# A change to a kernel

A Trainium2 kernel in raw Bass. Each change is traced through the code before it is run; then its result is given, and at the end why.

## The inputs

From the reference program:

~~~python
kernel_name = 'mk_adaln_d1_jaxref_r4_5c3852'
~~~

The reference program's inputs, by name, type and shape:

~~~text
L0_attn_x: float32 [2, 4096, 256]
L0_attn_time_maa_x: float32 [256]
L0_attn_time_maa: float32 [4, 1, 1, 256]
L0_attn_maa_w1: float32 [128, 256]
L0_attn_maa_w2: float32 [4, 32, 256]
L0_attn_decay_w1: float32 [64, 256]
L0_attn_decay_w2: float32 [64, 256]
L0_attn_aaa_w1: float32 [16, 256]
L0_attn_aaa_w2: float32 [16, 256]
L0_attn_kkk_w1: float32 [16, 256]
L0_attn_kkk_w2: float32 [16, 256]
L0_attn_gate_w1: float32 [128, 256]
L0_attn_gate_w2: float32 [128, 256]
L0_attn_ma_w1: float32 [16, 256]
L0_attn_ma_w2: float32 [16, 256]
L0_attn_mk_w1: float32 [16, 256]
L0_attn_mk_w2: float32 [16, 256]
L0_attn_time_decay: float32 [256]
L0_attn_time_faaaa: float32 [256]
L0_attn_time_aaaaa: float32 [256]
L0_attn_time_misc_a: float32 [256]
L0_attn_time_misc_k: float32 [256]
L0_attn_Wr: float32 [256, 256]
L0_attn_Wk: float32 [256, 256]
L0_attn_Wv: float32 [256, 256]
L0_attn_Wo: float32 [256, 256]
L0_attn_ln_w: float32 [256]
L0_attn_ln_b: float32 [256]
L0_ffn_wqkv: float32 [2, 256, 1536]
L0_ffn_q_scale: float32 [2, 64]
L0_ffn_k_scale: float32 [2, 64]
L0_ffn_wo: float32 [2, 512, 256]
L0_ffn_ln_g: float32 [2, 256]
L0_ffn_ln_b: float32 [2, 256]
L0_ffn_w1: float32 [2, 256, 1364]
L0_ffn_b1: float32 [2, 1364]
L0_ffn_w2: float32 [2, 682, 256]
L0_ffn_b2: float32 [2, 256]
L0_c: float32 [2, 256]
L0_wmod: float32 [256, 1536]
~~~

## The kernel

This version passes the check below. Parts that the changes do not touch are left out, as marked.

~~~python
import math
import concourse.bass as bass
from concourse import mybir
from contextlib import ExitStack
F32 = mybir.dt.float32
BF16 = mybir.dt.bfloat16
ALU = mybir.AluOpType
ACT = mybir.ActivationFunctionType
AX = mybir.AxisListType
P = 128
NB = 2
C = 256
CC = C // P
HS = 16
CH = 16
NCH = P // CH
# ... lines 17 to 43 left out
        self.sem, self.step, self.ahead = sem, step, ahead
    def after(self, unit, back=0):
        return (unit + (self.ahead + 1 - back)) * self.step
def signals(nc, ctx, names, streams, tag, ahead=START):
    out = {}
    for item in names.split():
        name, _, step = item.partition(":")
        made = [Signal(ctx.enter_context(nc.semaphore(f"{tag}_{name}{b}")), int(step or 1), ahead) for b in range(streams)]
        out[name] = made
    return out
def start_signals(nc, plain, *tables):
    with nc.Block() as block:
        @block.gpsimd
        def _(pool):
            for sem in plain:
                pool.sem_clear(sem)
            for table in tables:
                for made in table.values():
                    for s in made:
                        pool.sem_clear(s.sem)
                        pool.sem_inc(s.sem, s.ahead * s.step)
def setup_stage(nc, persist, a):
    modc, rows, constant = persist["modc"], persist["rows"], persist["const"]
    with ExitStack() as ctx:
        sb = lambda n, s, d=F32: ctx.enter_context(nc.sbuf_tensor(n, s, d))
        sem = lambda n: ctx.enter_context(nc.semaphore(n))
# ... lines 70 to 82 left out
        pm = ctx.enter_context(nc.psum_tensor("pmod", [P, 512], F32))
        pr = [ctx.enter_context(nc.psum_tensor(f"prow{k}", [P, 512], F32)) for k in range(2)]
# ... lines 85 to 151 left out
def mix_stage(nc, persist, a, T):
# ... lines 153 to 155 left out
    with ExitStack() as ctx:
        sb = lambda n, s, d=F32: [ctx.enter_context(nc.sbuf_tensor(f"{n}{b}", s, d)) for b in range(NB)]
        wp = ctx.enter_context(nc.sbuf_tensor("mixw", [P, ncols], F32))
        ones16 = ctx.enter_context(nc.sbuf_tensor("ones16", [P, P], F32))
        bonus = ctx.enter_context(nc.sbuf_tensor("bonus", [P, CC, P], F32))
        resets = ctx.enter_context(nc.sbuf_tensor("resets", [P, CC * P], F32))
# ... lines 162 to 170 left out
        gam, gami, gamp = (sb(n, full) for n in ("gam", "gami", "gamp"))
        kkn, aa, ba, m1, pq, kf, k2, k3, rk3 = (sb(n, full) for n in ("kkn", "aa", "ba", "m1", "pq", "kf", "k2", "k3", "rk3"))
        cm = sb("cm", [P, NCH, 2, CC, 2, CH])
        bk = sb("bk", [P, 2, CC, P])
# ... lines 175 to 177 left out
        pause = ctx.enter_context(nc.sbuf_tensor("pause", [P, NB], F32))
        bank = [[ctx.enter_context(nc.psum_tensor(f"mx{n}{b}", [P, 512], F32)) for n in "ABCD"] for b in range(NB)]
        S = signals(nc, ctx, "x_in:16 stats mean_var ln_var rstd xn xT carry h xx mix lo lo_tanh pm01 pm23 tm01 tm23 xm01 xm23 hidden rk_ps v_ps "
                    "hidden_sb rk_sb v_sb da_ps mm_ps g_ps kk_ps zb gates g_sb kk sq norm_ps clamped ln_norm inv_norm "
                    "abs_z exp_z ln_z min_z log_sig sig mk wm ek cum cprev gam gami gamp kkn a_t q_t aa ba b_t m1 pq kf "
                    "k2 k3 k_t rk3 rk_ps2 rkv gl vT_ps vT bkT_ps bkT bk_cm stored:48 t_stored:128", NB, "mx")
        s_w, s_c = ctx.enter_context(nc.semaphore("mx_w")), ctx.enter_context(nc.semaphore("mx_c"))
        start_signals(nc, (s_w, s_c), S)
# ... lines 186 to 188 left out
        chunks = lambda t: t.rearrange("p g (c t) -> p c g t", t=CH)
        by_head = lambda t, x: t[:, :, x].rearrange("t h g i -> t g h i")
        vc = lambda name, c: vec[:, VECS.index(name), c:c + 1]
        with nc.Block() as block:
            @block.sync
            def _(sp):
# ... lines 195 to 201 left out
                def window(i, more):
                    for b in range(NB):
                        sp.wait_ge(S["a_t"][b].sem, S["a_t"][b].after(i))
                        sp.wait_ge(S["q_t"][b].sem, S["q_t"][b].after(i))
                        sp.wait_ge(S["bk_cm"][b].sem, S["bk_cm"][b].after(i))
                        sp.dma_start(a["cm"][bass.ds(i, 1), :, :, :, b].rearrange("o p c x g y t -> (o p) (c x) (g y t)"),
                                     cm[b][:].rearrange("p c x g y t -> p (c x) (g y t)")).then_inc(S["stored"][b].sem, 16)
# ... lines 209 to 233 left out
            def _(dve):
                def window(i, more):
# ... lines 236 to 247 left out
                        dve.wait_ge(S["v_ps"][b].sem, S["v_ps"][b].after(i, 1))
                        nc.vector.tensor_tensor(xm[b][:, 2:4], tm[b][:, 2:4], h[b][:, :, 1:P + 1].unsqueeze(1).broadcast_to([P, 2, CC, P]),
                                                ALU.add).then_inc(S["xm23"][b].sem, 1)
                    for b in range(NB):
                        dve.wait_ge(S["kk_ps"][b].sem, S["kk_ps"][b].after(i))
                        dve.wait_ge(S["rk_sb"][b].sem, S["rk_sb"][b].after(i))
                        nc.vector.tensor_tensor(kk[b][:], bank[b][0][:, 0:C].rearrange("p (c t) -> p c t", c=CC), k[b][:],
                                                ALU.add).then_inc(S["kk"][b].sem, 1)
                    for b in range(NB):
                        dve.wait_ge(S["zb"][b].sem, S["zb"][b].after(i))
                        nc.vector.tensor_scalar(nm[b][:], zb[b][:], 0.0, None, ALU.min).then_inc(S["min_z"][b].sem, 1)
                        dve.wait_ge(S["gates"][b].sem, S["gates"][b].after(i))
                        nc.vector.tensor_scalar(mkp[b][:], tmk[b][:], 0.5, 0.5, ALU.mult, ALU.add).then_inc(S["mk"][b].sem, 1)
                        nc.vector.tensor_scalar(aa[b][:], ta[b][:], -0.5, -0.5, ALU.mult, ALU.add).then_inc(S["aa"][b].sem, 1)
                        nc.vector.tensor_scalar(m1[b][:], tma[b][:], -1.0, None, ALU.add).then_inc(S["m1"][b].sem, 1)
                        dve.wait_ge(S["norm_ps"][b].sem, S["norm_ps"][b].after(i))
                        nc.vector.tensor_scalar(nn[b][:], bank[b][0][:, C:2 * C].rearrange("p (c t) -> p c t", c=CC), 1e-24, None,
                                                ALU.max).then_inc(S["clamped"][b].sem, 1)
                        dve.wait_ge(S["m1"][b].sem, S["m1"][b].after(i))
                        nc.vector.scalar_tensor_tensor(out=pq[b][:], in0=ta[b][:], scalar=-1.0, in1=m1[b][:], op0=ALU.add,
                                                       op1=ALU.mult).then_inc(S["pq"][b].sem, 1)
                    if more:
                        for b in range(NB):
                            dve.wait_ge(S["x_in"][b].sem, S["x_in"][b].after(i + 1))
                            nc.vector.bn_stats(st[b][:], xt[b][:]).then_inc(S["stats"][b].sem, 1)
                    if more:
                        for b in range(NB):
                            dve.wait_ge(S["stats"][b].sem, S["stats"][b].after(i + 1))
                            dve.wait_ge(S["ln_var"][b].sem, S["ln_var"][b].after(i + 1, 1))
                            nc.vector.memset(pause[:, b:b + 1], 0.0)
                            nc.vector.bn_aggr(mv[b][:], st[b][:]).then_inc(S["mean_var"][b].sem, 1)
                    for b in range(NB):
                        dve.wait_ge(S["ln_z"][b].sem, S["ln_z"][b].after(i))
                        dve.wait_ge(S["min_z"][b].sem, S["min_z"][b].after(i))
                        nc.vector.tensor_tensor(L1[b][:], nm[b][:], lz[b][:], ALU.subtract).then_inc(S["log_sig"][b].sem, 1)
                        dve.wait_ge(S["pq"][b].sem, S["pq"][b].after(i))
                        nc.vector.tensor_scalar(kf[b][:], pq[b][:], -0.25, 1.0, ALU.mult, ALU.add).then_inc(S["kf"][b].sem, 1)
                    for b in range(NB):
                        dve.wait_ge(S["mk"][b].sem, S["mk"][b].after(i))
                        dve.wait_ge(S["log_sig"][b].sem, S["log_sig"][b].after(i))
                        nc.vector.scalar_tensor_tensor(out=wm[b][:], in0=L1[b][:], scalar=-0.5, in1=mkp[b][:], op0=ALU.add,
                                                       op1=ALU.mult).then_inc(S["wm"][b].sem, 1)
                        dve.wait_ge(S["kf"][b].sem, S["kf"][b].after(i))
                        nc.vector.tensor_tensor(k2[b][:], k[b][:], kf[b][:], ALU.mult).then_inc(S["k2"][b].sem, 1)
                    if more:
                        for b in range(NB):
                            dve.wait_ge(S["rstd"][b].sem, S["rstd"][b].after(i + 1))
                            dve.wait_ge(S["xT"][b].sem, S["xT"][b].after(i + 1, 1))
                            nc.vector.tensor_scalar(xn[b][:], xt[b][:], mv[b][:, 0:1], rstd[b][:], ALU.subtract, ALU.mult
                                                    ).then_inc(S["xn"][b].sem, 1)
                    for b in range(NB):
                        dve.wait_ge(S["sig"][b].sem, S["sig"][b].after(i))
                        nc.vector.tensor_tensor_scan(flat(cum[b]), resets[:], flat(sg[b]), 0.0, ALU.mult, ALU.add
                                                     ).then_inc(S["cum"][b].sem, 1)
                    for b in range(NB):
                        dve.wait_ge(S["inv_norm"][b].sem, S["inv_norm"][b].after(i))
                        nc.vector.tensor_tensor(kkn[b][:], kk[b][:], rn[b][:], ALU.mult).then_inc(S["kkn"][b].sem, 1)
                        dve.wait_ge(S["k2"][b].sem, S["k2"][b].after(i))
                        dve.wait_ge(S["ek"][b].sem, S["ek"][b].after(i))
                        nc.vector.tensor_tensor(k3[b][:], k2[b][:], ek[b][:], ALU.mult).then_inc(S["k3"][b].sem, 1)
                    if more:
                        for b in range(NB):
                            dve.wait_ge(S["h"][b].sem, S["h"][b].after(i + 1))
                            nc.vector.tensor_tensor(xx[b][:], h[b][:, :, 0:P], h[b][:, :, 1:P + 1], ALU.subtract
                                                    ).then_inc(S["xx"][b].sem, 1)
                    if more:
                        for b in range(NB):
                            dve.wait_ge(S["xx"][b].sem, S["xx"][b].after(i + 1))
                            dve.wait_ge(S["lo"][b].sem, S["lo"][b].after(i + 1, 1))
                            for c in range(CC):
                                last = nc.vector.scalar_tensor_tensor(out=mix[b][:, c, :], in0=xx[b][:, c, :], scalar=vc("maa_x", c),
                                                                      in1=h[b][:, c, 1:P + 1], op0=ALU.mult, op1=ALU.add)
                            last.then_inc(S["mix"][b].sem, 1)
                    for b in range(NB):
                        dve.wait_ge(S["stored"][b].sem, S["stored"][b].after(i, 1))
                        dve.wait_ge(S["kkn"][b].sem, S["kkn"][b].after(i))
                        dve.wait_ge(S["gamp"][b].sem, S["gamp"][b].after(i))
                        dve.wait_ge(S["bkT_ps"][b].sem, S["bkT_ps"][b].after(i, 1))
# ... lines 326 to 332 stand in the diff
                    for b in range(NB):
                        dve.wait_ge(S["rk_ps2"][b].sem, S["rk_ps2"][b].after(i))
                        nc.vector.tensor_tensor(gr[b][:, 1], bank[b][1][:, 0:C].rearrange("p (c t) -> p c t", c=CC), v[b][:],
                                                ALU.mult).then_inc(S["rkv"][b].sem, 1)
                dve.wait_ge(s_w, 48)
                for b in range(NB):
                    nc.vector.memset(h[b][:], 0.0)
                for c in range(CC):
                    last = nc.vector.tensor_scalar(bonus[:, c, :], ones16[:], vc("faaaa", c), None, ALU.mult)
                last.then_inc(s_c, 1)
                for b in range(NB):
                    dve.wait_ge(S["x_in"][b].sem, S["x_in"][b].after(0))
                    nc.vector.bn_stats(st[b][:], xt[b][:]).then_inc(S["stats"][b].sem, 1)
                for b in range(NB):
                    dve.wait_ge(S["stats"][b].sem, S["stats"][b].after(0))
                    dve.wait_ge(S["ln_var"][b].sem, S["ln_var"][b].after(0, 1))
                    nc.vector.memset(pause[:, b:b + 1], 0.0)
                    nc.vector.bn_aggr(mv[b][:], st[b][:]).then_inc(S["mean_var"][b].sem, 1)
                for b in range(NB):
                    dve.wait_ge(S["rstd"][b].sem, S["rstd"][b].after(0))
                    dve.wait_ge(S["xT"][b].sem, S["xT"][b].after(0, 1))
                    nc.vector.tensor_scalar(xn[b][:], xt[b][:], mv[b][:, 0:1], rstd[b][:], ALU.subtract, ALU.mult
                                            ).then_inc(S["xn"][b].sem, 1)
                for b in range(NB):
                    dve.wait_ge(S["h"][b].sem, S["h"][b].after(0))
                    nc.vector.tensor_tensor(xx[b][:], h[b][:, :, 0:P], h[b][:, :, 1:P + 1], ALU.subtract
                                            ).then_inc(S["xx"][b].sem, 1)
                for b in range(NB):
                    dve.wait_ge(S["xx"][b].sem, S["xx"][b].after(0))
                    dve.wait_ge(S["lo"][b].sem, S["lo"][b].after(0, 1))
                    for c in range(CC):
                        last = nc.vector.scalar_tensor_tensor(out=mix[b][:, c, :], in0=xx[b][:, c, :], scalar=vc("maa_x", c),
                                                              in1=h[b][:, c, 1:P + 1], op0=ALU.mult, op1=ALU.add)
                    last.then_inc(S["mix"][b].sem, 1)
                with dve.Fori(0, NW - 1) as i:
                    window(i, True)
                window(NW - 1, False)
            @block.gpsimd
            def _(pool):
                with pool.Fori(0, NW) as i:
                    for b in range(NB):
                        pool.wait_ge(S["tm01"][b].sem, S["tm01"][b].after(i))
                        pool.wait_ge(S["v_ps"][b].sem, S["v_ps"][b].after(i, 1))
                        nc.gpsimd.tensor_tensor(xm[b][:, 0:2], tm[b][:, 0:2], h[b][:, :, 1:P + 1].unsqueeze(1).broadcast_to([P, 2, CC, P]),
                                                ALU.add).then_inc(S["xm01"][b].sem, 1)
                    for b in range(NB):
                        pool.wait_ge(S["cum"][b].sem, S["cum"][b].after(i))
                        nc.gpsimd.tensor_tensor(cprev[b][:], cum[b][:], sg[b][:], ALU.subtract).then_inc(S["cprev"][b].sem, 1)
                    for b in range(NB):
                        pool.wait_ge(S["kkn"][b].sem, S["kkn"][b].after(i))
                        pool.wait_ge(S["aa"][b].sem, S["aa"][b].after(i))
                        nc.gpsimd.tensor_tensor(ba[b][:], kkn[b][:], aa[b][:], ALU.mult).then_inc(S["ba"][b].sem, 1)
                        pool.wait_ge(S["k3"][b].sem, S["k3"][b].after(i))
                        nc.gpsimd.tensor_tensor(rk3[b][:], r[b][:], k3[b][:], ALU.mult).then_inc(S["rk3"][b].sem, 1)
                        pool.wait_ge(S["gam"][b].sem, S["gam"][b].after(i))
                        pool.wait_ge(S["stored"][b].sem, S["stored"][b].after(i, 1))
                        nc.gpsimd.tensor_tensor(cm[b][:, :, 0, :, 1, :], chunks(r[b][:]), chunks(gam[b][:]), ALU.mult).then_inc(S["q_t"][b].sem, 1)
# ... lines 390 to 399 stand in the diff
                    for b in range(NB):
                        act.wait_ge(S["lo"][b].sem, S["lo"][b].after(i))
                        act.wait_ge(S["pm23"][b].sem, S["pm23"][b].after(i, 1))
                        nc.scalar.activation(lot[b][:], bank[b][0][:, 0:P], ACT.Tanh).then_inc(S["lo_tanh"][b].sem, 1)
                def window(i, more):
                    for b in range(NB):
                        act.wait_ge(S["hidden"][b].sem, S["hidden"][b].after(i))
                        act.wait_ge(S["kk_ps"][b].sem, S["kk_ps"][b].after(i, 1))
                        act.wait_ge(S["g_ps"][b].sem, S["g_ps"][b].after(i, 1))
                        nc.scalar.activation(th_w[b][0:64, :], bank[b][1][0:64, 0:P], ACT.Tanh)
                        nc.scalar.copy(th_w[b][64:128, :], bank[b][1][64:128, 0:P])
                        nc.scalar.activation(th_g[b][:], bank[b][1][:, P:2 * P], ACT.Tanh)
                        nc.scalar.activation(th_k[b][0:64, :], bank[b][1][0:64, 2 * P:3 * P], ACT.Tanh)
                        nc.scalar.copy(th_k[b][64:128, :], bank[b][1][64:128, 2 * P:3 * P]).then_inc(S["hidden_sb"][b].sem, 1)
                        act.wait_ge(S["rk_ps"][b].sem, S["rk_ps"][b].after(i))
                        act.wait_ge(S["q_t"][b].sem, S["q_t"][b].after(i, 1))
                        act.wait_ge(S["k2"][b].sem, S["k2"][b].after(i, 1))
                        nc.scalar.copy(flat(r[b]), bank[b][0][:, 0:C])
                        nc.scalar.copy(flat(k[b]), bank[b][0][:, C:2 * C]).then_inc(S["rk_sb"][b].sem, 1)
                        act.wait_ge(S["v_ps"][b].sem, S["v_ps"][b].after(i))
                        act.wait_ge(S["rkv"][b].sem, S["rkv"][b].after(i, 1))
                        nc.scalar.copy(flat(v[b]), bank[b][2][:, 0:C]).then_inc(S["v_sb"][b].sem, 1)
                    for b in range(NB):
                        act.wait_ge(S["da_ps"][b].sem, S["da_ps"][b].after(i))
                        act.wait_ge(S["pq"][b].sem, S["pq"][b].after(i, 1))
                        act.wait_ge(S["aa"][b].sem, S["aa"][b].after(i, 1))
                        act.wait_ge(S["abs_z"][b].sem, S["abs_z"][b].after(i, 1))
                        for c in range(CC):
                            last = nc.scalar.activation(zb[b][:, c, :], bank[b][3][:, c * P:(c + 1) * P], ACT.Identity, bias=vc("decay", c))
                        last.then_inc(S["zb"][b].sem, 1)
                        for c in range(CC):
                            nc.scalar.activation(ta[b][:, c, :], bank[b][3][:, C + c * P:C + (c + 1) * P], ACT.Tanh, scale=0.5,
                                                 bias=half[:, 0, c:c + 1])
                        act.wait_ge(S["mm_ps"][b].sem, S["mm_ps"][b].after(i))
                        for c in range(CC):
                            nc.scalar.activation(tma[b][:, c, :], bank[b][1][:, c * P:(c + 1) * P], ACT.Tanh, scale=0.5,
                                                 bias=half[:, 1, c:c + 1])
                        for c in range(CC):
                            last = nc.scalar.activation(tmk[b][:, c, :], bank[b][1][:, C + c * P:C + (c + 1) * P], ACT.Tanh, scale=0.5,
                                                        bias=half[:, 2, c:c + 1])
                        last.then_inc(S["gates"][b].sem, 1)
                    act.preload_act_table_set(LN_EXP)
                    for b in range(NB):
                        act.wait_ge(S["kk"][b].sem, S["kk"][b].after(i))
                        nc.scalar.activation(sq[b][:], kk[b][:], ACT.Square).then_inc(S["sq"][b].sem, 1)
                        act.wait_ge(S["g_ps"][b].sem, S["g_ps"][b].after(i))
                        act.wait_ge(S["stored"][b].sem, S["stored"][b].after(i, 1))
                        nc.scalar.copy(gr[b][:, 0].rearrange("p c t -> p (c t)"), bank[b][2][:, 0:C]).then_inc(S["g_sb"][b].sem, 1)
                        act.wait_ge(S["vT_ps"][b].sem, S["vT_ps"][b].after(i))
                        act.wait_ge(S["t_stored"][b].sem, S["t_stored"][b].after(i, 1))
                        nc.scalar.copy(by_head(vt[b], 0), bank[b][2][:, C:2 * C].rearrange("t (g h i) -> t g h i", g=CC, h=HP)).then_inc(S["vT"][b].sem, 1)
                        act.wait_ge(S["zb"][b].sem, S["zb"][b].after(i))
                        nc.scalar.activation(az[b][:], zb[b][:], ACT.Abs).then_inc(S["abs_z"][b].sem, 1)
                    if more:
                        for b in range(NB):
                            act.wait_ge(S["mean_var"][b].sem, S["mean_var"][b].after(i + 1))
                            nc.scalar.activation(lnv[b][:], mv[b][:, 1:2], ACT.Ln, bias=const[:, 0:1]).then_inc(S["ln_var"][b].sem, 1)
                            act.wait_ge(S["ln_var"][b].sem, S["ln_var"][b].after(i + 1))
                            act.wait_ge(S["xn"][b].sem, S["xn"][b].after(i + 1, 1))
                            nc.scalar.activation(rstd[b][:], lnv[b][:], ACT.Exp, scale=-0.5).then_inc(S["rstd"][b].sem, 1)
                    for b in range(NB):
                        act.wait_ge(S["abs_z"][b].sem, S["abs_z"][b].after(i))
                        nc.scalar.activation(ez[b][:], az[b][:], ACT.Exp, scale=-1.0).then_inc(S["exp_z"][b].sem, 1)
                    for b in range(NB):
                        act.wait_ge(S["exp_z"][b].sem, S["exp_z"][b].after(i))
                        nc.scalar.activation(lz[b][:], ez[b][:], ACT.Ln, bias=const[:, 1:2]).then_inc(S["ln_z"][b].sem, 1)
                    for b in range(NB):
                        act.wait_ge(S["clamped"][b].sem, S["clamped"][b].after(i))
                        nc.scalar.activation(az[b][:], nn[b][:], ACT.Ln, scale=LNSCALE).then_inc(S["ln_norm"][b].sem, 1)
                        act.wait_ge(S["log_sig"][b].sem, S["log_sig"][b].after(i))
                        nc.scalar.activation(sg[b][:], L1[b][:], ACT.Exp).then_inc(S["sig"][b].sem, 1)
                    for b in range(NB):
                        act.wait_ge(S["ln_norm"][b].sem, S["ln_norm"][b].after(i))
                        nc.scalar.activation(rn[b][:], az[b][:], ACT.Exp, scale=-0.5, bias=const[:, 2:3]).then_inc(S["inv_norm"][b].sem, 1)
                        act.wait_ge(S["wm"][b].sem, S["wm"][b].after(i))
                        nc.scalar.activation(ek[b][:], wm[b][:], ACT.Exp).then_inc(S["ek"][b].sem, 1)
                    if more:
                        for b in range(NB):
# ... lines 478 to 487 left out
                    for b in range(NB):
# ... lines 489 to 491 left out
                        nc.scalar.activation(gami[b][:], cum[b][:], ACT.Exp, scale=KAPPA).then_inc(S["gami"][b].sem, 1)
# ... lines 493 to 525 left out
            def _(pe):
# ... lines 527 to 545 left out
                def window(i, more):
# ... lines 547 to 604 left out
                        for b in range(NB):
                            pe.wait_ge(S["mix"][b].sem, S["mix"][b].after(i + 1))
                            project(bank[b][0][:, 0:P], "maa1", 0, P, mix[b]).then_inc(S["lo"][b].sem, 1)
                    for b in range(NB):
                        A, B, Cb, D = bank[b]
                        pe.wait_ge(S["rk3"][b].sem, S["rk3"][b].after(i))
                        pe.wait_ge(S["gates"][b].sem, S["gates"][b].after(i))
                        for c in range(CC):
                            last = mm(B[:, c * P:(c + 1) * P], bonus[:, c, :], rk3[b][:, c, :], start=True, stop=True)
                        last.then_inc(S["rk_ps2"][b].sem, 1)
                    if more:
                        mixtures(i + 1)
                    for b in range(NB):
                        A, B, Cb, D = bank[b]
                        pe.wait_ge(S["b_t"][b].sem, S["b_t"][b].after(i))
                        pe.wait_ge(S["k_t"][b].sem, S["k_t"][b].after(i))
                        pe.wait_ge(S["clamped"][b].sem, S["clamped"][b].after(i))
                        pe.wait_ge(S["rkv"][b].sem, S["rkv"][b].after(i))
                        for g in range(CC):
                            nc.tensor.transpose(A[:, C + g * P:C + (g + 1) * P], bk[b][:, 0, g], ident[:])
                        for g in range(CC):
                            last = nc.tensor.transpose(B[:, C + g * P:C + (g + 1) * P], bk[b][:, 1, g], ident[:])
                        last.then_inc(S["bkT_ps"][b].sem, 1)
                pe.wait_ge(s_w, 48)
                pe.wait_ge(s_c, 1)
                for b in range(NB):
                    A, B, Cb, D = bank[b]
                    pe.wait_ge(S["xn"][b].sem, S["xn"][b].after(0))
                    pe.wait_ge(S["clamped"][b].sem, S["clamped"][b].after(0, 1))
                    pe.wait_ge(S["kk"][b].sem, S["kk"][b].after(0, 1))
                    for c in range(CC):
                        last = nc.tensor.transpose(A[:, c * P:(c + 1) * P], xn[b][:, c * P:(c + 1) * P], ident[:])
                    last.then_inc(S["xT"][b].sem, 1)
                for b in range(NB):
                    pe.wait_ge(S["mix"][b].sem, S["mix"][b].after(0))
                    project(bank[b][0][:, 0:P], "maa1", 0, P, mix[b]).then_inc(S["lo"][b].sem, 1)
                mixtures(0)
                with pe.Fori(0, NW - 1) as i:
                    window(i, True)
                window(NW - 1, False)
def scan_stage(nc, persist, a, T):
    NU = 2 * (T // P)
    UC = NCH // 2
    BG = NB * CC
    LEAD = 4
    const, ident = persist["const"], persist["ident"]
    with ExitStack() as ctx:
        sb = lambda n, s: ctx.enter_context(nc.sbuf_tensor("sc_" + n, s, F32))
        early = sb("early", [P, UC, 2, NB, CC, 2, CH])
        late = [sb(f"late{k}", [P, UC, NB, CC, 2, CH]) for k in range(2)]
        tok = [sb(f"tok{k}", [P, UC, NB, 2, CC, HS]) for k in range(2)]
        gl = [sb(f"gl{k}", [P, NB, CC, UC]) for k in range(2)]
        v = [sb(f"v{c}", [P, NB, CC, HS]) for c in range(UC)]
        bx, kx = ([sb(f"{n}{k}", [P, BG, HQ, CH]) for k in range(2)] for n in ("bx", "kx"))
        ax, qx, bT, kT = ([sb(f"{n}{c}", [P, BG, HQ, CH]) for c in range(UC)] for n in ("ax", "qx", "bT", "kT"))
        att = [sb(f"att{k}", [P, UC, BG, 4, CH]) for k in range(2)]
        part = [sb(f"part{k}", [P, UC, BG, 4, CH]) for k in range(2)]
        tt = [sb(f"tt{k}", [P, UC, BG, CH]) for k in range(2)]
        d_ak, d_t, d_qb, d_qk = ([sb(f"{n}{k}", [P, BG, HQ, CH]) for k in range(2)] for n in ("d_ak", "d_t", "d_qb", "d_qk"))
        prob = [sb(f"prob{k}", [P, CH, CH]) for k in range(2)]
        sol = [sb(f"sol{k}", [P, CH, CH]) for k in range(2)]
        step_ = sb("step", [P, CH * CH])
        causal, headmask, eye = sb("causal", [P, 2, CH]), sb("headmask", [P, HQ]), sb("eye", [P, CH, CH])
        state = [sb(f"state{k}", [P, BG, HS]) for k in range(2)]
        p_sb, sa_sb, s_sum = sb("p", [P, BG, HS]), sb("sa", [P, BG, HS]), sb("ssum", [P, BG, HS])
        y = [sb(f"y{k}", [P, UC, BG, HS]) for k in range(2)]
        dev, ysq = (sb(n, [P, UC * BG, HS]) for n in ("dev", "ysq"))
        yn = sb("yn", [P, CC, NCH, NB, HS])
        mean, mean16, var, lnv, rs = (sb(n, [P, UC * BG]) for n in ("mean", "mean16", "var", "lnv", "rs"))
        ps = lambda n: ctx.enter_context(nc.psum_tensor("sc_" + n, [P, 512], F32))
        P_ps, SA_ps, S_ps = (ps(n) for n in ("P", "SA", "S"))
        Y_ps, AB_ps = ([ps(f"{n}{k}") for k in range(2)] for n in ("Y", "AB"))
        first16 = lambda bank: bank[:].rearrange("p (q r i) -> p q r i", q=BG, i=HS)[:, :, 0, :]
        S = signals(nc, ctx, "bk_x ab_ps att_sb ax_x kT_x d_ak d_t d_qk d_qb p_ps p_sb sa_ps sa_sb s_ps s_sum s_sb y_ps y_sb",
                    1, "sc", ahead=LEAD)
        S = {k_: v_[0] for k_, v_ in S.items()}
        slot = signals(nc, ctx, "early_in:16 v_in:16", UC, "sl")
        Hf = signals(nc, ctx, "late_in:32 gl_in:16 part_in:16 tt_in:16 att_out:16 part_out:16 prob_in:16 solved inv_out:16 "
# ... lines 683 to 690 stand in the diff
        def first_chunk(w, k):
            return w * NCH + k * UC
        def bg(t):
            return t.rearrange("p b g i -> p (b g) i")
        def halfwise(engine, unit):
            unit(0, 0)
            unit(0, 1)
            unit(1, 0)
            with engine.Fori(1, NU // 2 - 3) as i:
                unit(i, 1)
                unit(i + 1, 0)
            for u in range(NU - 5, NU):
                unit(u // 2, u % 2)
        def exists(w, k, units):
            return not isinstance(w, int) or 2 * w + k + units < NU
        with nc.Block() as block:
            @block.sync
            def _(sp):
                sp.dma_start(causal[:], a["causal"]).then_inc(s_c, 16)
                sp.dma_start(headmask[:], a["headmask"]).then_inc(s_c, 16)
                sp.dma_start(eye[:], a["eye16"][:, 0]).then_inc(s_c, 16)
                def freed(name, n):
                    if not isinstance(n, int) or n >= 0:
                        sp.wait_ge(S[name].sem, S[name].after(n))
                def load_early(w, k, c):
                    sp.wait_ge(S["ab_ps"].sem, S["ab_ps"].after(first_chunk(w, k) + c, UC))
                    sp.dma_start(early[:, c].rearrange("p x b g y t -> p (x b g y t)"),
                                 a["cm"][bass.ds(w, 1), :, k * UC + c].rearrange("o p x b g y t -> (o p) (x b g y t)")
# ... lines 719 to 724 stand in the diff
                def load_late(w, k):
                    freed("kT_x", first_chunk(w, k) - 1 - UC)
                    sp.dma_start(late[k][:].rearrange("p c b g y t -> p c (b g y t)"),
                                 a["cm"][bass.ds(w, 1), :, k * UC:(k + 1) * UC, 0].rearrange("o p c b g y t -> (o p) c (b g y t)")
                                 ).then_inc(Hf["late_in"][k].sem, 16)
                    sp.dma_start(tok[k][:].rearrange("p c b x g i -> p (c b) (x g i)"),
                                 a["tok"][bass.ds(w, 1), :, k * UC:(k + 1) * UC, :, 1:3].rearrange("o p c b x g i -> (o p) (c b) (x g i)")
                                 ).then_inc(Hf["late_in"][k].sem, 16)
                def load_gl(w, k):
                    freed("s_sb", first_chunk(w, k) - 1 - UC)
                    sp.dma_start(gl[k][:].rearrange("p b g c -> p (b g) c"),
                                 a["gl"][bass.ds(w, 1), :, :, :, k * UC:(k + 1) * UC].rearrange("o p b g c -> (o p) (b g) c")
                                 ).then_inc(Hf["gl_in"][k].sem, 16)
                def load_part(w, k):
                    sp.wait_ge(Hf["part_out"][k].sem, Hf["part_out"][k].after(w))
                    for name in ("d_ak", "d_qk", "d_qb"):
                        freed(name, first_chunk(w, k) - 1 - UC)
                    sp.dma_start(part[k][:].rearrange("p c q z t -> p (c q z t)"),
                                 a["part"][bass.ds(w * 2 + k, 1)].rearrange("o p n -> (o p) n")).then_inc(Hf["part_in"][k].sem, 16)
                def pose(w, k):
                    u = bass.ds(w * 2 + k, 1)
                    sp.wait_ge(S["att_sb"].sem, S["att_sb"].after(first_chunk(w, k) + UC - 1))
                    sp.dma_start(a["att"][u].rearrange("o (c q) h m t -> (o h m) c q t", c=UC), att[k][:, :, :, 0, :]
                                 ).then_inc(Hf["att_out"][k].sem, 16)
                    sp.dma_start(a["part"][u].rearrange("o p n -> (o p) n"), att[k][:].rearrange("p c q z t -> p (c q z t)")
                                 ).then_inc(Hf["part_out"][k].sem, 16)
                def load_problem(w, k):
                    sp.wait_ge(Hf["att_out"][k].sem, Hf["att_out"][k].after(w))
                    sp.wait_ge(Hf["solved"][k].sem, Hf["solved"][k].after(w, 1))
                    sp.dma_start(prob[k][:], a["att"][bass.ds(w * 2 + k, 1)].rearrange("o q h m t -> (o q h) m t")
                                 ).then_inc(Hf["prob_in"][k].sem, 16)
                def store_solution(w, k):
                    sp.wait_ge(Hf["solved"][k].sem, Hf["solved"][k].after(w))
                    sp.dma_start(a["inv"][bass.ds(w * 2 + k, 1)].rearrange("o q h m t -> (o q h) m t"), sol[k][:]
                                 ).then_inc(Hf["inv_out"][k].sem, 16)
                def load_t(w, k):
                    sp.wait_ge(Hf["inv_out"][k].sem, Hf["inv_out"][k].after(w))
                    freed("d_t", first_chunk(w, k) - 1 - UC)
                    sp.dma_start(tt[k][:], a["inv"][bass.ds(w * 2 + k, 1)].rearrange("o (c q) h m t -> (o h m) c q t", c=UC)
                                 ).then_inc(Hf["tt_in"][k].sem, 16)
                def store_y(w, heads):
                    sp.wait_ge(Hf["yn"][1].sem, Hf["yn"][1].after(w))
                    for h in heads:
                        for b in range(NB):
                            sp.dma_start(a["y_tok"][b, bass.ds(w, 1), :, :, :, h].rearrange("o c t g i -> (o t) g c i"),
                                         yn[h * CH:(h + 1) * CH, :, :, b]).then_inc(y_out.sem, 16)
                for c in range(UC):
                    load_early(0, 0, c)
                for c in range(UC):
                    load_v(0, 0, c)
                load_late(0, 0)
                load_gl(0, 0)
                for c in range(UC):
                    load_early(0, 1, c)
                pose(0, 0)
                load_problem(0, 0)
                for c in range(UC):
                    load_early(1, 0, c)
                pose(0, 1)
                load_problem(0, 1)
                for c in range(UC):
                    load_early(1, 1, c)
                pose(1, 0)
                store_solution(0, 0)
                load_part(0, 0)
                load_t(0, 0)
                for c in range(UC):
                    load_early(2, 0, c)
                load_problem(1, 0)
                pose(1, 1)
                store_solution(0, 1)
                def unit(w, k):
                    heads = (range(HP // 2, HP) if k else range(HP // 2)) if not isinstance(w, int) or w > 0 else range(0)
                    if exists(w, k, 1):
                        n1 = shift(w, k, 1)
                        load_late(*n1)
                        load_part(*n1)
# ... lines 802 to 823 left out
            def _(pool):
# ... lines 825 to 827 left out
                def prepare(w, k, c):
                    m = first_chunk(w, k) + c
                    pool.wait_ge(slot["early_in"][c].sem, slot["early_in"][c].after(w * 2 + k))
# ... lines 831 to 846 left out
                pool.wait_ge(s_c, 48)
# ... lines 848 to 862 left out
            def _(pe):
                mm = nc.tensor.matmul
                halves = (slice(0, QH), slice(QH, P))
                def products(m, c):
                    pe.wait_ge(S["bk_x"].sem, S["bk_x"].after(m))
                    pe.wait_ge(S["att_sb"].sem, S["att_sb"].after(m, 2))
                    pe.sem_inc(s_pass, 1)
# ... lines 870 to 884 left out
                def value_part(n, c, u):
                    pe.wait_ge(slot["v_in"][c].sem, slot["v_in"][c].after(u))
                    pe.wait_ge(S["d_ak"].sem, S["d_ak"].after(n))
                    pe.wait_ge(S["p_sb"].sem, S["p_sb"].after(n, 1))
                    pe.sem_inc(s_pass, 1)
                    stacked(P_ps, d_ak[c % 2], bg(v[c][:]), True, False)
                def chunk(u, c, more, ahead):
# ... lines 892 to 896 left out
                    pe.sem_inc(s_pass, 1)
                    stacked(P_ps, ax[c], s_in, False, True).then_inc(S["p_ps"].sem, 1)
                    pe.wait_ge(S["y_sb"].sem, S["y_sb"].after(n, 2))
                    pe.sem_inc(s_pass, 1)
                    stacked(Y, qx[c], s_in, True, False)
                    pe.wait_ge(S["d_qk"].sem, S["d_qk"].after(n))
                    pe.sem_inc(s_pass, 1)
# ... lines 904 to 907 left out
                    pe.sem_inc(s_pass, 1)
                    stacked(SA_ps, d_t[c % 2], p_sb, True, True).then_inc(S["sa_ps"].sem, 1)
                    pe.wait_ge(S["kT_x"].sem, S["kT_x"].after(n))
                    pe.sem_inc(s_pass, 1)
# ... lines 912 to 915 left out
                    pe.sem_inc(s_pass, 1)
                    stacked(S_ps, bT[c], sa_sb, False, True).then_inc(S["s_ps"].sem, 1)
                    pe.wait_ge(S["d_qb"].sem, S["d_qb"].after(n))
                    pe.sem_inc(s_pass, 1)
# ... lines 920 to 924 left out
                pe.wait_ge(s_state, 1)
# ... lines 926 to 933 left out
            def _(act):
# ... lines 935 to 980 left out
                act.wait_ge(s_c, 48)
# ... lines 982 to 990 left out
            def _(dve):
                dve.wait_ge(s_c, 48)
                nc.vector.memset(state[0][:], 0.0).then_inc(s_state, 1)
# ... lines 994 to 1015 left out
                def solve(w, k, m0, m1):
                    x = sol[k]
                    if m0 == 0:
                        dve.wait_ge(Hf["prob_in"][k].sem, Hf["prob_in"][k].after(w))
                        dve.wait_ge(Hf["inv_out"][k].sem, Hf["inv_out"][k].after(w, 1))
                        nc.vector.tensor_copy(x[:], eye[:]).then_inc(s_chain, 1)
                        chain[0] += 1
                    for m in range(m0, m1):
                        rows, cols = m + 1, CH - 1 - m
                        prod = step_[:, 0:rows * cols].rearrange("p (r t) -> p r t", r=rows)
                        dve.wait_ge(s_chain, chain[0])
                        nc.vector.tensor_tensor(prod, prob[k][:, m:m + 1, m + 1:CH].broadcast_to([P, rows, cols]),
                                                x[:, 0:rows, m:m + 1].broadcast_to([P, rows, cols]), ALU.mult).then_inc(s_chain, 1)
                        chain[0] += 1
                        dve.wait_ge(s_chain, chain[0])
                        ins = nc.vector.tensor_tensor(x[:, 0:rows, m + 1:CH], x[:, 0:rows, m + 1:CH], prod, ALU.add)
                        if m < CH - 2:
                            ins.then_inc(s_chain, 1)
                            chain[0] += 1
                        else:
                            ins.then_inc(Hf["solved"][k].sem, 1)
                            dve.sem_clear(s_chain)
# ... lines 1038 to 1101 left out
def gate_stage(nc, persist, a, T):
# ... lines 1103 to 1106 left out
    with ExitStack() as ctx:
        sb = lambda n, s: [ctx.enter_context(nc.sbuf_tensor(f"ga_{n}{k}", s, F32)) for k in range(len(streams))]
        wo = ctx.enter_context(nc.sbuf_tensor("ga_wo", [P, CC, C], F32))
        wos = [ctx.enter_context(nc.sbuf_tensor(f"ga_wos{b}", [P, CC, C], F32)) for b in range(NB)]
        zero = ctx.enter_context(nc.sbuf_tensor("ga_zero", [P, CC, 1], F32))
        pause = ctx.enter_context(nc.sbuf_tensor("ga_pause", [P, len(streams)], F32))
# ... lines 1113 to 1116 left out
        bank = [[ctx.enter_context(nc.psum_tensor(f"ga{n}{k}", [P, 512], F32)) for n in "AB"] for k in range(len(streams))]
        S = signals(nc, ctx, "y_in:16 gr_in:16 x_in:16 yT yl z1 z out_ps xa stats mean_var ln_var rstd xn xT h0 xa_out:16 h0_out:16",
                    len(streams), "ga")
        s_c, s_ws, s_zero = (ctx.enter_context(nc.semaphore(f"ga_{n}")) for n in ("const", "wos", "zero"))
        start_signals(nc, (s_c, s_ws, s_zero), S)
        each = lambda: enumerate(streams)
        with nc.Block() as block:
            @block.sync
            def _(sp):
                sp.dma_start(wo[:], a["wo_attn"]).then_inc(s_c, 16)
# ... lines 1127 to 1191 left out
            def _(dve):
                nc.vector.memset(zero[:], 0.0).then_inc(s_zero, 1)
                dve.wait_ge(s_c, 16)
# ... lines 1195 to 1248 left out
def local_stage(nc, persist, a, T, layer):
# ... lines 1250 to 1255 left out
    with ExitStack() as ctx:
        one = lambda n, s, d=F32: ctx.enter_context(nc.sbuf_tensor(f"l{layer}_{n}", s, d))
# ... lines 1258 to 1280 left out
        bank = [[ctx.enter_context(nc.psum_tensor(f"l{layer}{n}{s}", [P, 512], F32)) for n in "ABCD"] for s in range(NB)]
        sems = {n: ctx.enter_context(nc.semaphore(f"l{layer}_{n}")) for n in ("w", "set", "prep", "bias", "zero")}
        R = signals(nc, ctx, "tab", 1, f"l{layer}r")
        S = signals(nc, ctx, "q_ps k_ps v_ps qsq ksq v_sb ss_q ss clamped ln_n rn rq8 kn qm qr k12 kr qT_ps kT_ps qT kT "
                    "mask0 wo_ps carry x1 mean_ps dev dsq var_ps ln_v rstd hn w2_ps hout yT t1 "
                    "xa_in:16 outt out:16", 2, f"l{layer}")
# ... lines 1287 to 1290 left out
        I = [signals(nc, ctx, "h_in:8 rot_in:8", 2, f"l{layer}i{w}_") for w in range(2)]
# ... lines 1292 to 1335 left out
        with nc.Block() as block:
# ... lines 1337 to 1634 left out
            def _(pe):
# ... lines 1636 to 1646 left out
                def att(s, u, w, part):
# ... lines 1648 to 1672 left out
                    if part in ("scores", "values"):
# ... lines 1674 to 1687 left out
                        def turn(hp):
# ... lines 1689 to 1696 left out
                            for x in range(2):
                                for slot in range(2):
                                    at = (2 * x + slot) * P
                                    last_ = nc.tensor.transpose(turned(s, hp)[:, at:at + P], pn[s][:, 2 * hp + x, slot * P:(slot + 1) * P], ident[:])
                            last_.then_inc(Q["pt_ps"][s].sem, 1)
                        def values(hp):
# ... lines 1703 to 1705 left out
                            for slot in range(2):
                                for x in range(2):
                                    last_ = mm(bank[s][OUT[hp % 2]][x * DH:(x + 1) * DH, 0:P], V[s][:, slot, 2 * hp + x],
                                               pT[s][:, 2 * hp + x, slot], start=(slot == 0), stop=(slot == 1))
# ... lines 1710 to 1762 left out
def run_stages(nc, a, T, stages=("setup", "mix", "scan", "gate", "local0", "local1")):
    with ExitStack() as ctx:
        sb = lambda n, s: ctx.enter_context(nc.sbuf_tensor(n, s, F32))
# ... lines 1766 to 1787 left out
def lay_out(inp):
# ... lines 1789 to 1815 left out
    before, own = np.where(kx < q, neg, 0), np.where(kx > q, neg, 0)
# ... lines 1817 to 1844 left out
    return {k_: np.ascontiguousarray(v_) for k_, v_ in out.items()}
SCRATCH = lambda T: {
    "cm": [T // P, P, NCH, 2, NB, CC, 2, CH], "gr": [NB, T // P, P, 2 * CC * P], "gl": [T // P, P, NB, CC, NCH],
# ... lines 1848 to 1851 left out
def kernel(**inputs):
# ... lines 1853 to 1857 left out
    a = {n: nc.dram_tensor("in_" + n, v.shape, mybir.dt.from_np(v.dtype), kind="ExternalInput").ap() for n, v in arrays.items()}
    a.update({n: nc.dram_tensor("scratch_" + n, s, F32, kind="Internal").ap() for n, s in SCRATCH(T).items()})
    a["out"] = nc.dram_tensor("out_0", [NB, T, C], F32, kind="ExternalOutput").ap()
    run_stages(nc, a, T)
    got = run_bass_kernel_spmd(nc, [{"in_" + n: v for n, v in arrays.items()}], core_ids=[0])
    return got.results[0]["out_0"]
~~~

## The check

Each version is built for the chip and then run in the instruction-level simulator with its race detector on. The run must end, and the outputs must be finite and agree with the reference within bounds. A version can fail by a data race, a semaphore race, a deadlock, NaN or inf, wrong values, a read of memory that it has not written, or a refusal by the build. The simulator fills memory that was never written with NaN and refuses most reads of bytes that still belong to an earlier tile.

## Change 1, to the kernel above

~~~diff
--- before.py
+++ after.py
@@ -326,7 +326,6 @@
                         nc.vector.tensor_tensor(cm[b][:, :, 0, :, 0, :], chunks(kkn[b][:]), chunks(gamp[b][:]), ALU.mult).then_inc(S["a_t"][b].sem, 1)
                         dve.wait_ge(S["k3"][b].sem, S["k3"][b].after(i))
                         dve.wait_ge(S["gami"][b].sem, S["gami"][b].after(i))
-                        dve.wait_ge(S["bk_cm"][b].sem, S["bk_cm"][b].after(i, 1))
                         nc.vector.tensor_tensor(bk[b][:, 1], k3[b][:], gami[b][:], ALU.mult).then_inc(S["k_t"][b].sem, 1)
                         dve.wait_ge(S["ba"][b].sem, S["ba"][b].after(i))
                         nc.vector.tensor_tensor(bk[b][:, 0], ba[b][:], gami[b][:], ALU.mult).then_inc(S["b_t"][b].sem, 1)
@@ -390,10 +389,11 @@
                         nc.gpsimd.tensor_copy(gl[b][:], gam[b][:].rearrange("p g (c t) -> p g c t", t=CH)[:, :, :, CH - 1]
                                               ).then_inc(S["gl"][b].sem, 1)
                     for b in range(NB):
-                        pool.wait_ge(S["k_t"][b].sem, S["k_t"][b].after(i))
-                        nc.gpsimd.tensor_copy(cm[b][:, :, 1, :, 1, :], chunks(bk[b][:, 1]))
-                        pool.wait_ge(S["b_t"][b].sem, S["b_t"][b].after(i))
-                        nc.gpsimd.tensor_copy(cm[b][:, :, 1, :, 0, :], chunks(bk[b][:, 0])).then_inc(S["bk_cm"][b].sem, 1)
+                        pool.wait_ge(S["ba"][b].sem, S["ba"][b].after(i))
+                        pool.wait_ge(S["gami"][b].sem, S["gami"][b].after(i))
+                        nc.gpsimd.tensor_tensor(cm[b][:, :, 1, :, 1, :], chunks(k3[b][:]), chunks(gami[b][:]), ALU.mult)
+                        nc.gpsimd.tensor_tensor(cm[b][:, :, 1, :, 0, :], chunks(ba[b][:]), chunks(gami[b][:]), ALU.mult
+                                                ).then_inc(S["bk_cm"][b].sem, 1)
             @block.scalar
             def _(act):
                 def low_rank(i):
@@ -683,8 +683,9 @@
                      "sum mean dev ysq var lnv rs yn", 2, "sh")
         Wn = signals(nc, ctx, "y_out:256", 1, "sw")
         y_out = Wn["y_out"][0]
-        s_c, s_chain, s_state, s_pass = (ctx.enter_context(nc.semaphore(n)) for n in ("sc_const", "sc_chain", "sc_state0", "sc_pass"))
-        start_signals(nc, (s_c, s_chain, s_state, s_pass), {k_: [v_] for k_, v_ in S.items()}, slot, Hf, Wn)
+        s_c, s_chain, s_state, s_pass, s_free = (ctx.enter_context(nc.semaphore(n)) for n in
+                                                 ("sc_const", "sc_chain", "sc_state0", "sc_pass", "sc_free"))
+        start_signals(nc, (s_c, s_chain, s_state, s_pass, s_free), {k_: [v_] for k_, v_ in S.items()}, slot, Hf, Wn)
         chain = [0]
         def shift(w, k, units):
             return w + (k + units) // 2, (k + units) % 2
@@ -719,6 +720,7 @@
                                  ).then_inc(slot["early_in"][c].sem, 16)
                 def load_v(w, k, c):
                     sp.wait_ge(S["y_ps"].sem, S["y_ps"].after(first_chunk(w, k) + c, UC))
+                    sp.sem_inc(s_free, 1)
                     sp.dma_start(v[c][:].rearrange("p b g i -> p b (g i)"),
                                  a["tok"][bass.ds(w, 1), :, k * UC + c, :, 0].rearrange("o p b g i -> (o p) b (g i)")
                                  ).then_inc(slot["v_in"][c].sem, 16)
~~~

### Trace

1. Hunks in order.
 - Hunk 1 (DVE, mix stage): drops the wait on `bk_cm` `after(i, 1)` before the write of `bk[b][:, 1]`.
 - Hunk 2 (GpSimd, mix stage): the two copies from `bk` into `cm[b][:, :, 1]` become products `k3 * gami` and `ba * gami`. Waits on `k_t` and `b_t` become waits on `ba` and `gami`.
 - Hunk 3 (scan stage): a new semaphore `s_free`, cleared by `start_signals`.
 - Hunk 4 (SP, scan stage): `sp.sem_inc(s_free, 1)` between the `y_ps` wait and the `v[c]` load.

2. Hunk 1: who can still be reading `bk[b]` when DVE overwrites it in window i? Old readers were the GpSimd copies and the PE transposes. The copies are gone. The PE transposes end in `last.then_inc(S["bkT_ps"][b].sem, 1)`, and DVE has `dve.wait_ge(S["bkT_ps"][b].sem, S["bkT_ps"][b].after(i, 1))` above the write. For i=0 this is the start value. For i=1 it needs the transposes of window 0, and for i=NW-1 those of NW-2. The first three transposes carry no increment, but matmuls start and complete in program order on TensorE, as the Trainium skill's TensorE page states, so the fourth covers them. `bk` is protected.

3. Hunk 2, values. `bk[:, 1]` was `k3 * gami` and went to `cm[..., 1, :, 1, :]`. The new product is `k3 * gami` at the same index. `bk[:, 0]` was `ba * gami` and went to y=0, again the same. Destination shape is [128, 8, 2, 16], since NCH=128/16=8. `chunks(t)` rearranges `p g (c t) -> p c g t`, giving [128, 8, 2, 16] from [128, 2, 128]. The shapes agree, with three free dimensions, as in the `q_t` product. All operands are fp32 in SBUF, so the rule that GpSimd cannot touch PSUM is not met.

4. Reads after writes in hunk 2. `k3` is written by DVE. Is there a wait for it, now that `k_t` is gone? The previous GpSimd loop has `pool.wait_ge(S["k3"][b].sem, S["k3"][b].after(i))` before `rk3`, for both b, earlier in the same stream. `ba` comes from GpSimd itself and has its own wait. `gami` is written by ACT with an increment of `gami`, and has its own wait. All three sources are complete before the products.

5. `cm` slot x=1 against the store DMA of window i-1: `pool.wait_ge(S["stored"][b].sem, S["stored"][b].after(i, 1))` precedes `q_t` for both b. The step is 48, so the target covers all three DMAs of the window. With i=1 the cm store of window 0 must have landed. The writes to x=1 come after that wait.
 SP waits for `a_t`, `q_t` and `bk_cm` before the new store. The first product has no increment. Each Q7 core begins its share of the second product only after its share of the first, and the second completes only when all eight cores have drained, so `bk_cm` covers both.

6. Overwriting `gami` in window i+1: GpSimd is a new reader, and the waits before ACT's `gami` write are partly left out. Do printed lines hold ACT back? In window i+1, before its `g_sb` copy, ACT has `act.wait_ge(S["stored"][b].sem, S["stored"][b].after(i, 1))`, evaluated at i+1, hence stored(i). The cm DMA counted in stored(i) was issued only after SP's wait on `bk_cm`(i). That increment comes with the end of the GpSimd products. The `gami` write is later in ACT's stream. For i+1=1, both streams b pass this wait before the Exp calls. The last window has the same wait outside `more`. The chain is products(i), `bk_cm`, DMA, `stored`, ACT, `gami`(i+1).

7. Overwriting `k3` in window i+1: DVE's line is `nc.vector.tensor_tensor(k3[b][:], k2[b][:], ek[b][:], ALU.mult)`, behind `dve.wait_ge(S["ek"][b].sem, ...after(i))`. ACT produces `ek`(i+1) after the stored(i) wait of step 6. So the late GpSimd read of `k3`(i) is finished. The removed DVE wait on `bk_cm` sat after the `k3` write anyway.

8. Overwriting `ba` in window i+1: GpSimd formerly waited for `b_t`(i), which ordered DVE's read of `ba`. That is gone. Can `ba`(i+1) run over DVE's read in `b_t`(i)? GpSimd waits on `kkn` at i+1 before writing `ba`. DVE issues `kkn`(i+1) a window later than `b_t`(i). The strict FIFO of VectorE and the intervening waits decide completion: PE waits `b_t`(i) before the transposes at the end of window i, and in window i+1 PE feeds `da_ps`, `mm_ps` and then ACT's `inv_norm`, on which `kkn`(i+1) waits. So the DVE read is over. GpSimd's own earlier read of `ba` is finished too: `kkn`(i+1) follows ACT's `inv_norm`(i+1), which comes after the stored(i) wait of step 6.

9. Other protections carried by the lost GpSimd waits.
 - `rk3`(i+1) over PE's read: it follows `k3`(i+1), which follows DVE's wait on `rk_ps2`(i).
 - `cprev`(i+1) over ACT's read for `gamp`(i): it follows `cum`(i+1), after DVE's wait on `gamp`(i).
 - `xm01`(i+1) waits for `v_ps`(i) and for `tm01`(i+1), which stems from `mixtures(i + 1)`, issued by PE after the window-i projections.
 - `aa` and `kkn` are read only by the `ba` product, and DVE waits `ba`(i) before leaving window i.
 None depended solely on `b_t`.

10. Semaphore counts. `bk_cm` still rises once per window and stream, and SP is its printed waiter; the next rise needs stored(i), after SP's wait. `gami` now has another waiter, GpSimd, and its next increment follows stored(i), hence after that waiter has passed. `k_t` and `b_t` keep PE as waiter; their next rise needs `bkT_ps`(i). `ba` keeps one producer, whose next rise needs `kkn`(i+1), later than DVE's wait.
 Cycle question: `bk_cm`(i) now needs `k3`, `ba` and `gami` of window i, a subset of what `k_t` and `b_t` needed. DVE waits for one thing fewer. No new edge closes a loop.

11. Hunks 3 and 4. `s_free` is cleared in the start block with the other plain semaphores. SP alone increments it and nobody waits on it, so no wait can be met wrongly. The `y_ps` wait stands before the increment, and the sequencer takes both in order before issuing the DMA; should the wait be attached to the increment, SP still cannot reach the DMA first. The load of `v[c]` thus stays behind PE's last read, and `v_in` keeps its 16. The scan stage's printed semaphore names, at one, two or eight streams, stay far under the mix stage's 150-odd.

12. Weighing: every old reader removed leaves a remaining wait that suffices, and each new reader is closed. The riskiest new access is GpSimd's late read of `gami` and `k3`, against the next window's writes. It is closed by ACT's wait on `stored` before the `g_sb` copy, together with SP's wait on `bk_cm`. The forecast is that this version will pass, with the left-out lines as the remaining uncertainty.

Verdict before the run: it passes the check (chance of passing: 93 in 100).

### Result

The version passed the check. It also gave the right result on a Trainium2 chip.

## Why change 1 passed

A near version failed with a data race:

~~~text
RaceCondition: Single-core race (core 0)
READ(ba0) without proper synchronization with prior op WRITE(ba0) which is Pool instruction #19, but this READ is only synchronized with Pool instructions through #17.
Prior Instruction I-1051 :  PL TensorTensor wait:S[mx_aa0]>=R[Pool_tmp_1035] out=[dt.float32@ba0_set:[[256, 128], [1, 256]]] in=[dt.float32@kkn0_set:[[256, 128], [1, 256]], dt.float32@aa0_set:[[256, 128], [1, 256]]] op=AluOpType.mult  update:S[mx_ba0]++1
[cut]
~~~

From that version to this one:

~~~diff
--- before.py
+++ after.py
@@ -390,4 +390,5 @@
                                               ).then_inc(S["gl"][b].sem, 1)
                     for b in range(NB):
+                        pool.wait_ge(S["ba"][b].sem, S["ba"][b].after(i))
                         pool.wait_ge(S["gami"][b].sem, S["gami"][b].after(i))
                         nc.gpsimd.tensor_tensor(cm[b][:, :, 1, :, 1, :], chunks(k3[b][:]), chunks(gami[b][:]), ALU.mult)
~~~

The riskiest place is the new GpSimd product `chunks(ba[b][:]), chunks(gami[b][:])`. It reads `ba`, which GpSimd itself wrote earlier in the same window. Before the change DVE waited for `ba`, and GpSimd only copied from `bk`, after `k_t` and `b_t`. Now GpSimd reads `ba` directly, and `pool.wait_ge(S["ba"][b].sem, S["ba"][b].after(i))` makes it wait for the completed write.

The near version differs only by lacking that line. Its message names the pair's write: `PL TensorTensor` with `update:S[mx_ba0]++1`, Pool instruction #19. The read of `ba0` was synchronized with Pool only through #17. Waiting on `gami` did not cover #19.

The rule comes from the message: program order on Pool does not order a read after a write, so a wait that covers the write, or an explicit drain, is needed. The GPSIMD page of the Trainium skill states this for partitions that a different core wrote in the preceding instruction. Here both operands are `ba[b]` from the same start partition, so that page's case is not shown. The near version on a chip was not run.

The late reads of `k3` and `gami` stay safe because SP stores `cm` only after `bk_cm`, and ACT waits on `stored` before the next window's `ek` and `gami`.

The trace in hindsight. The forecast was right. Step 4 decided it, with "`ba` comes from GpSimd itself and has its own wait". Steps 6 and 7 close the late reads.

Step 9 is false where it says "`aa` and `kkn` are read only by the `ba` product": DVE also reads `kkn` for `a_t`, in its own stream. Step 11 is false in "one, two or eight streams": `UC = NCH // 2` is 4, so `slot` has four. Neither alters the finding.

Step 6 noted that the waits before the `gami` write are partly left out and closed on printed lines. The pass settles the doubts about left-out lines as far as the check goes.

To carry over. When a GpSimd instruction is changed to read a buffer that GpSimd itself wrote, check for a wait that covers that write, or an explicit drain, before the read. Then follow the next overwrite of each new source back to a semaphore that the new read must release.
